# Graph-attention score matmuls moved to float32r with a two-part split of the neighbour term, and SBUF rows and constants repacked to make room

A Trainium2 kernel in raw Bass, reviewed for correctness before it was run.

## The reference

~~~python
import numpy as np
import jax
import jax.numpy as jnp
def _softmax(x, axis=-1):
    return jax.nn.softmax(x, axis=axis)
def _gelu(x):
    return jax.nn.gelu(x, approximate=True)
def _silu(x):
    return jax.nn.silu(x)
def _sigmoid(x):
    return jax.nn.sigmoid(x)
def _layernorm(x, axis=-1, eps=1e-05):
    m = jnp.mean(x, axis=axis, keepdims=True)
    v = jnp.var(x, axis=axis, keepdims=True)
    return (x - m) / jnp.sqrt(v + eps)
def _scatter_add(tgt, idx, src, axis=0):
    return tgt.at[idx].add(src)
def _segment_sum(src, seg, n):
    return jax.ops.segment_sum(src, seg, n)
kernel_name = 'mk_adj_ffn_d2_adj_r2_1b211c'
def setup_inputs(seed: int=0):
    np.random.seed(seed)
    _w = jnp.asarray
    def _rec_inputs():
        import jax
        import jax.numpy as jnp
        _gk = jax.random.key(seed)
        x = 7.22e-05 + 1 * jax.random.normal(jax.random.fold_in(_gk, 1), (32, 256, 256), jnp.float32)
        _w = (1.0 + jnp.arange(256, dtype=jnp.float32)) ** (-0.5)
        _w = _w / _w.mean()
        _pij = jnp.clip(0.0625 * _w[:, None] * _w[None, :], 0.0, 1.0)
        _a = jax.random.uniform(jax.random.fold_in(_gk, 2), (32, 256, 256)) < _pij
        adj = _a.astype(jnp.int32)
        return (x, adj)
    x, adj = _rec_inputs()
    def _L0_gnn_setup():
        import jax, jax.numpy as jnp
        import numpy as np
        EMBED_DIM = 256
        N_HEADS = 8
        HEAD_DIM = EMBED_DIM // N_HEADS
        NEG_INF = -1000000000.0
        key = jax.random.key(seed)
        ks = jax.random.split(key, 10)
        bs, n_agents = (64, 128)
        inputs = jax.random.normal(ks[0], (bs, n_agents, EMBED_DIM), dtype=jnp.float32)
        adj = jax.random.randint(ks[1], (bs, n_agents, n_agents), 0, 2, dtype=jnp.int32)
        s = 1.0 / np.sqrt(EMBED_DIM)
        Wq = jax.random.normal(ks[2], (EMBED_DIM, EMBED_DIM), dtype=jnp.float32) * s
        Wk = jax.random.normal(ks[3], (EMBED_DIM, EMBED_DIM), dtype=jnp.float32) * s
        Wv = jax.random.normal(ks[4], (EMBED_DIM, EMBED_DIM), dtype=jnp.float32) * s
        Wo = jax.random.normal(ks[5], (EMBED_DIM, EMBED_DIM), dtype=jnp.float32) * s
        bq = jnp.zeros((EMBED_DIM,), jnp.float32)
        bk = jnp.zeros((EMBED_DIM,), jnp.float32)
        bv = jnp.zeros((EMBED_DIM,), jnp.float32)
        bo = jnp.zeros((EMBED_DIM,), jnp.float32)
        return {'inputs': inputs, 'adj': adj, 'Wq': Wq, 'bq': bq, 'Wk': Wk, 'bk': bk, 'Wv': Wv, 'bv': bv, 'Wo': Wo, 'bo': bo}
    _L0_gnn_all = _L0_gnn_setup()
    _L0_gnn_in = {k: v for k, v in _L0_gnn_all.items() if k in ('Wq', 'bq', 'Wk', 'bk', 'Wv', 'bv', 'Wo', 'bo')}
    del _L0_gnn_all
    def _L0_ffn_setup():
        import jax, jax.numpy as jnp
        import numpy as np
        INPUT_SIZE = 256
        HIDDEN_SIZE = 256
        key = jax.random.key(seed)
        ks = jax.random.split(key, 9)
        B, T, I, H = (64, 256, INPUT_SIZE, HIDDEN_SIZE)
        scale = 1.0 / np.sqrt(I + H)
        x = jax.random.normal(ks[0], (B, T, I), dtype=jnp.float32)
        def lin(kw, kb):
            W = jax.random.uniform(kw, (I + H, H), minval=-scale, maxval=scale, dtype=jnp.float32)
            b = jax.random.uniform(kb, (H,), minval=-scale, maxval=scale, dtype=jnp.float32)
            return (W, b)
        W_f, b_f = lin(ks[1], ks[2])
        W_i, b_i = lin(ks[3], ks[4])
        W_c, b_c = lin(ks[5], ks[6])
        W_o, b_o = lin(ks[7], ks[8])
        return {'x': x, 'W_f': W_f, 'b_f': b_f, 'W_i': W_i, 'b_i': b_i, 'W_c': W_c, 'b_c': b_c, 'W_o': W_o, 'b_o': b_o}
    _L0_ffn_all = _L0_ffn_setup()
    _L0_ffn_in = {k: v for k, v in _L0_ffn_all.items() if k in ('W_f', 'b_f', 'W_i', 'b_i', 'W_c', 'b_c', 'W_o', 'b_o')}
    del _L0_ffn_all
    def _L1_gnn_setup():
        import jax, jax.numpy as jnp
        import numpy as np
        L = 3
        D = 256
        B, N = (8, 512)
        EPS = 1e-05
        def layernorm(x, gamma, beta):
            mu = jnp.mean(x, axis=-1, keepdims=True)
            var = jnp.var(x, axis=-1, keepdims=True)
            return (x - mu) * jax.lax.rsqrt(var + EPS) * gamma + beta
        key = jax.random.key(seed)
        ks = jax.random.split(key, 12)
        s = 1.0 / np.sqrt(D)
        node_features = jax.random.normal(ks[0], (B, N, D), dtype=jnp.float32)
        adjacency_matrix = jax.random.randint(ks[1], (B, N, N), 0, 2, dtype=jnp.int32)
        return {'node_features': node_features, 'adjacency_matrix': adjacency_matrix, 'attn_w': jax.random.normal(ks[2], (L, 2 * D), dtype=jnp.float32) * (1.0 / np.sqrt(2 * D)), 'attn_b': jax.random.normal(ks[3], (L,), dtype=jnp.float32) * 0.01, 'W1': jax.random.normal(ks[4], (L, D, 4 * D), dtype=jnp.float32) * s, 'b1': jnp.zeros((L, 4 * D), dtype=jnp.float32), 'W2': jax.random.normal(ks[5], (L, 4 * D, D), dtype=jnp.float32) * (1.0 / np.sqrt(4 * D)), 'b2': jnp.zeros((L, D), dtype=jnp.float32), 'g1': jnp.ones((L, D), dtype=jnp.float32), 'beta1': jnp.zeros((L, D), dtype=jnp.float32), 'g2': jnp.ones((L, D), dtype=jnp.float32), 'beta2': jnp.zeros((L, D), dtype=jnp.float32)}
    _L1_gnn_all = _L1_gnn_setup()
    _L1_gnn_in = {k: v for k, v in _L1_gnn_all.items() if k in ('attn_w', 'attn_b', 'W1', 'b1', 'W2', 'b2', 'g1', 'beta1', 'g2', 'beta2')}
    del _L1_gnn_all
    def _L1_ffn_setup():
        import jax, jax.numpy as jnp
        import numpy as np
        FP8_MAX = 448.0
        K, N = (256, 256)
        key = jax.random.key(seed)
        kx, kw = jax.random.split(key)
        x = jax.random.normal(kx, (8, 4096, K), dtype=jnp.float32)
        weight = jax.random.normal(kw, (K, N), dtype=jnp.float32) * 0.02
        return {'x': x, 'weight': weight}
    _L1_ffn_all = _L1_ffn_setup()
    _L1_ffn_in = {k: v for k, v in _L1_ffn_all.items() if k in ('weight',)}
    del _L1_ffn_all
    return {'x': x, 'adj': adj, 'L0_gnn_Wq': _L0_gnn_in['Wq'], 'L0_gnn_bq': _L0_gnn_in['bq'], 'L0_gnn_Wk': _L0_gnn_in['Wk'], 'L0_gnn_bk': _L0_gnn_in['bk'], 'L0_gnn_Wv': _L0_gnn_in['Wv'], 'L0_gnn_bv': _L0_gnn_in['bv'], 'L0_gnn_Wo': _L0_gnn_in['Wo'], 'L0_gnn_bo': _L0_gnn_in['bo'], 'L0_ffn_W_f': _L0_ffn_in['W_f'], 'L0_ffn_b_f': _L0_ffn_in['b_f'], 'L0_ffn_W_i': _L0_ffn_in['W_i'], 'L0_ffn_b_i': _L0_ffn_in['b_i'], 'L0_ffn_W_c': _L0_ffn_in['W_c'], 'L0_ffn_b_c': _L0_ffn_in['b_c'], 'L0_ffn_W_o': _L0_ffn_in['W_o'], 'L0_ffn_b_o': _L0_ffn_in['b_o'], 'L1_gnn_attn_w': _L1_gnn_in['attn_w'], 'L1_gnn_attn_b': _L1_gnn_in['attn_b'], 'L1_gnn_W1': _L1_gnn_in['W1'], 'L1_gnn_b1': _L1_gnn_in['b1'], 'L1_gnn_W2': _L1_gnn_in['W2'], 'L1_gnn_b2': _L1_gnn_in['b2'], 'L1_gnn_g1': _L1_gnn_in['g1'], 'L1_gnn_beta1': _L1_gnn_in['beta1'], 'L1_gnn_g2': _L1_gnn_in['g2'], 'L1_gnn_beta2': _L1_gnn_in['beta2'], 'L1_ffn_weight': _L1_ffn_in['weight']}
def reference(x, adj, L0_gnn_Wq, L0_gnn_bq, L0_gnn_Wk, L0_gnn_bk, L0_gnn_Wv, L0_gnn_bv, L0_gnn_Wo, L0_gnn_bo, L0_ffn_W_f, L0_ffn_b_f, L0_ffn_W_i, L0_ffn_b_i, L0_ffn_W_c, L0_ffn_b_c, L0_ffn_W_o, L0_ffn_b_o, L1_gnn_attn_w, L1_gnn_attn_b, L1_gnn_W1, L1_gnn_b1, L1_gnn_W2, L1_gnn_b2, L1_gnn_g1, L1_gnn_beta1, L1_gnn_g2, L1_gnn_beta2, L1_ffn_weight):
    import jax
    import jax.numpy as jnp
    def _L0_gnn_ref(inputs, adj, Wq, bq, Wk, bk, Wv, bv, Wo, bo):
        import jax, jax.numpy as jnp
        import numpy as np
        EMBED_DIM = 256
        N_HEADS = 8
        HEAD_DIM = EMBED_DIM // N_HEADS
        NEG_INF = -1000000000.0
        bs, n, _ = inputs.shape
        q = (inputs @ Wq + bq).reshape(bs, n, N_HEADS, HEAD_DIM)
        k = (inputs @ Wk + bk).reshape(bs, n, N_HEADS, HEAD_DIM)
        v = (inputs @ Wv + bv).reshape(bs, n, N_HEADS, HEAD_DIM)
        logits = jnp.einsum('bqhd,bkhd->bhqk', q, k) / np.sqrt(HEAD_DIM)
        mask = (adj > 0)[:, None, :, :]
        logits = jnp.where(mask, logits, NEG_INF)
        attn = jax.nn.softmax(logits, axis=-1)
        out = jnp.einsum('bhqk,bkhd->bqhd', attn, v).reshape(bs, n, EMBED_DIM)
        out = out @ Wo + bo
        return jax.nn.relu(out)
    def _L0_ffn_ref(x, W_f, b_f, W_i, b_i, W_c, b_c, W_o, b_o):
        import jax, jax.numpy as jnp
        import numpy as np
        INPUT_SIZE = 256
        HIDDEN_SIZE = 256
        B, T, I = x.shape
        H = W_f.shape[1]
        h0 = jnp.zeros((B, H), dtype=x.dtype)
        c0 = jnp.zeros((B, H), dtype=x.dtype)
        def step(carry, x_t):
            h_prev, c_prev = carry
            combined = jnp.concatenate((x_t, h_prev), axis=1)
            f_t = jax.nn.sigmoid(combined @ W_f + b_f)
            i_t = jax.nn.sigmoid(combined @ W_i + b_i)
            c_tilde = jnp.tanh(combined @ W_c + b_c)
            c_t = f_t * c_prev + i_t * c_tilde
            o_t = jax.nn.sigmoid(combined @ W_o + b_o)
            h_t = o_t * jnp.tanh(c_t)
            return ((h_t, c_t), h_t)
        _, hs = jax.lax.scan(step, (h0, c0), jnp.swapaxes(x, 0, 1))
        return jnp.swapaxes(hs, 0, 1)
    def _L1_gnn_ref(node_features, adjacency_matrix, attn_w, attn_b, W1, b1, W2, b2, g1, beta1, g2, beta2):
        import jax, jax.numpy as jnp
        import numpy as np
        L = 3
        D = 256
        B, N = (8, 512)
        EPS = 1e-05
        def layernorm(x, gamma, beta):
            mu = jnp.mean(x, axis=-1, keepdims=True)
            var = jnp.var(x, axis=-1, keepdims=True)
            return (x - mu) * jax.lax.rsqrt(var + EPS) * gamma + beta
        n = adjacency_matrix.shape[-1]
        mask = adjacency_matrix.astype(jnp.float32) + jnp.eye(n, dtype=jnp.float32) > 0
        x = node_features
        d = x.shape[-1]
        for l in range(attn_w.shape[0]):
            si = x @ attn_w[l, :d]
            sj = x @ attn_w[l, d:]
            scores = si[:, :, None] + sj[:, None, :] + attn_b[l]
            scores = jnp.where(scores >= 0, scores, 0.2 * scores)
            scores = jnp.where(mask, scores, -jnp.inf)
            attn = jax.nn.softmax(scores, axis=-1)
            agg = jnp.einsum('bij,bjd->bid', attn, x)
            h = layernorm(x + agg, g1[l], beta1[l])
            ff = jax.nn.gelu(h @ W1[l] + b1[l], approximate=False) @ W2[l] + b2[l]
            x = layernorm(h + ff, g2[l], beta2[l])
        return x
    def _L1_ffn_ref(x, weight):
        import jax, jax.numpy as jnp
        import numpy as np
        FP8_MAX = 448.0
        K, N = (256, 256)
        B, S, _ = x.shape
        x2d = x.reshape(-1, K)
        x_amax = jnp.max(jnp.abs(x2d))
        x_scale = FP8_MAX / jnp.maximum(x_amax, 1e-12)
        x_fp8 = jnp.clip(x2d * x_scale, -FP8_MAX, FP8_MAX).astype(jnp.float8_e4m3fn)
        w_amax = jnp.max(jnp.abs(weight))
        w_scale = FP8_MAX / jnp.maximum(w_amax, 1e-12)
        w_fp8 = jnp.clip(weight.T * w_scale, -FP8_MAX, FP8_MAX).astype(jnp.float8_e4m3fn)
        res = jnp.matmul(x_fp8.astype(jnp.float32), w_fp8.astype(jnp.float32).T)
        out = res * (1.0 / x_scale * (1.0 / w_scale))
        return out.reshape(B, S, N).astype(x.dtype)
    x = x + _L0_gnn_ref(_layernorm(x, axis=-1), adj, L0_gnn_Wq, L0_gnn_bq, L0_gnn_Wk, L0_gnn_bk, L0_gnn_Wv, L0_gnn_bv, L0_gnn_Wo, L0_gnn_bo)
    x = x + _L0_ffn_ref(_layernorm(x, axis=-1), L0_ffn_W_f, L0_ffn_b_f, L0_ffn_W_i, L0_ffn_b_i, L0_ffn_W_c, L0_ffn_b_c, L0_ffn_W_o, L0_ffn_b_o)
    x = x + _L1_gnn_ref(_layernorm(x, axis=-1), adj, L1_gnn_attn_w, L1_gnn_attn_b, L1_gnn_W1, L1_gnn_b1, L1_gnn_W2, L1_gnn_b2, L1_gnn_g1, L1_gnn_beta1, L1_gnn_g2, L1_gnn_beta2)
    x = x + _L1_ffn_ref(_layernorm(x, axis=-1), L1_ffn_weight)
    return x
_drawn_inputs = setup_inputs
def setup_inputs(seed=0):
    import zlib
    import numpy as np
    out = dict(_drawn_inputs(seed))
    spreads = {'L0_gnn_bq': (0.0, 0.355),
     'L0_gnn_bk': (0.0, 2.0),
     'L0_gnn_bv': (0.0, 0.1),
     'L0_gnn_bo': (0.0, 0.1),
     'L1_gnn_b1': (0.0, 0.1),
     'L1_gnn_b2': (0.0, 0.1),
     'L1_gnn_g1': (1.0, 0.2),
     'L1_gnn_beta1': (0.0, 0.1),
     'L1_gnn_g2': (1.0, 0.2),
     'L1_gnn_beta2': (0.0, 0.1)}
    factors = {'L0_ffn_W_f': 5.04,
     'L0_ffn_b_f': 58.8,
     'L0_ffn_W_i': 3.014,
     'L0_ffn_b_i': 51.448,
     'L0_ffn_W_o': 3.03,
     'L0_ffn_b_o': 47.338,
     'L1_gnn_attn_b': 64.0}
    for name, (base, spread) in spreads.items():
        noise = np.random.default_rng([zlib.crc32(name.encode()), seed]).standard_normal(out[name].shape)
        drawn = base * np.exp(spread * noise) if base else spread * noise
        out[name] = jnp.asarray(drawn.astype(out[name].dtype))
    for name, factor in factors.items():
        out[name] = (out[name] * factor).astype(out[name].dtype)
    return out
~~~

## The kernel before

This version passed the check below.

Parts that the change does not touch are left out, as marked.

~~~python
from contextlib import ExitStack
import numpy as np
import concourse.bass as bass
from concourse import mybir
F32 = mybir.dt.float32
BF16 = mybir.dt.bfloat16
I32 = mybir.dt.int32
ALU = mybir.AluOpType
ACT = mybir.ActivationFunctionType
AX = mybir.AxisListType
P = 128
B, N, D = 32, 256, 256
NT = N // P
KC = D // P
H, HD = 8, 32
HG = P // HD
L = 3
FF = 4 * D
MC = FF // P
EPS = 1e-5
MASKED = -1e30
GATES = 4
Q = 4
HQ = D // Q
SEG = 8
# ... lines 26 to 33 left out
def constants(nc, t):
    with ExitStack() as ctx:
        cleared = ctx.enter_context(nc.semaphore("cleared"))
        made = ctx.enter_context(nc.semaphore("made"))
        with nc.Block() as block:
            @block.gpsimd
            def _(pool):
                pool.memset(t.ident[:, :], 0.0).then_inc(cleared, 1)
                pool.memset(t.ones[:, :], 1.0)
                pool.memset(t.power[:, :], -0.5)
# ... lines 44 to 51 left out
def attention_phase(nc, t, a):
    with ExitStack() as ctx:
        def sb(name, shape, dt=F32):
            return ctx.enter_context(nc.sbuf_tensor("a_" + name, shape, dt))
        def ps(name):
            return ctx.enter_context(nc.psum_tensor("a_" + name, [P, 512], F32))
        def sem(name):
            return ctx.enter_context(nc.semaphore("a_" + name))
# ... lines 60 to 94 left out
        with nc.Block() as block:
# ... lines 96 to 113 left out
            def _(pool):
                def rsqrt1(b):
                    pool.wait_ge(mv1_done, b + 1)
                    pool.tensor_tensor(veps1[:, :, 0], mv1[:, :, 1], t.eps[:, :], ALU.add).then_inc(veps1_done, 1)
                    pool.wait_ge(veps1_done, b + 1)
                    pool.tensor_tensor(rstd1[:, :, 0], veps1[:, :, 0], t.power[:, :], ALU.pow).then_inc(rstd1_done, 1)
                def rsqrt2(b):
                    pool.wait_ge(mv2_done, b + 1)
                    pool.tensor_tensor(veps2[:, :, 0], mv2[:, :, 1], t.eps[:, :], ALU.add).then_inc(veps2_done, 1)
                    pool.wait_ge(veps2_done, b + 1)
                    pool.tensor_tensor(rstd2[:, :, 0], veps2[:, :, 0], t.power[:, :], ALU.pow).then_inc(rstd2_done, 1)
                rsqrt1(0)
                rsqrt1(1)
# ... lines 127 to 179 left out
            def _(dve):
# ... lines 181 to 190 left out
                def masks(b):
                    after(dve, scores_ps, b * H)
                    dve.tensor_scalar(mask[:, :], adj[:, :, :].rearrange("p t n -> p (t n)"), 0.0, MASKED,
                                      ALU.is_le, ALU.mult).then_inc(mask_done, 1)
                def moments1(b):
                    alone(dve, x_in, b * 16 + 16, passed)
# ... lines 197 to 215 left out
                def largest(b, h):
                    dve.wait_ge(scores_ps, b * H + h + 1)
                    dve.tensor_reduce(nmax[:, h, :], score_bank[h % 2][:, :].rearrange("p (t k) -> p t k", t=NT), AX.X,
                                      ALU.max, negate=True).then_inc(max_done, 1)
                def odd_out(b, h):
                    dve.wait_ge(turned_ps, b * H + h + 1)
                    after(dve, heads_ps, b * 2 + h // HG)
                    dve.tensor_copy(probsT[h % HG][:, :, :], turn_bank[1][:, :]).then_inc(odd_done, 1)
                def heads_out(b, g):
# ... lines 225 to 227 left out
                    dve.wait_ge(rden_done, b * 2 + g + 1)
                    dve.tensor_tensor(outT[:, g, :], head_bank[:, 0:N], rden[:, :], ALU.mult).then_inc(heads_done, 1)
                def residual(b):
                    dve.wait_ge(proj_ps, b + 1)
# ... lines 232 to 236 left out
                    dve.scalar_tensor_tensor(out=t.x[:, b, :, :], in0=gated[:, :, :], scalar=0.0, in1=t.x[:, b, :, :],
                                             op0=ALU.max, op1=ALU.add).then_inc(x_done, 1)
                def moments2(b):
                    alone(dve, x_done, b + 1, passed)
# ... lines 241 to 291 left out
                dve.wait_ge(rows_in, 4 * 16)
                dve.tensor_scalar(bqs_col[:, :], bq_col[:, :], HD ** -0.5, None, ALU.mult).then_inc(bqs_done, 1)
                graph(0, False, True)
                with dve.Fori(1, B - 1) as b:
# ... lines 296 to 302 left out
            def _(pe):
# ... lines 304 to 313 left out
                def turn_xn2(b):
                    pe.wait_ge(xn2_done, b + 1)
                    pe.wait_ge(even_done, (H // 2) * (min(b + 2, B) if isinstance(b, int) else b + 2))
                    turn(turn_bank[0], xn2).then_inc(xn2T_ps, 1)
                def queries(b, m):
# ... lines 319 to 434 left out
def lstm_phase(nc, t, a, hidden):
    with ExitStack() as ctx:
        def sb(name, shape, dt=F32):
            return ctx.enter_context(nc.sbuf_tensor("l_" + name, shape, dt))
        def sem(name):
            return ctx.enter_context(nc.semaphore("l_" + name))
# ... lines 441 to 448 left out
        gate_bank, o_bank = ([ctx.enter_context(nc.psum_tensor(f"l_{n}{i}", [P, 512], F32)) for i in range(2)] for n in "GO")
        CELL = 3
# ... lines 451 to 457 left out
        STEPS = 2 * SEG
        names = ("f", "i", "c", "o")
        n_weights = 16 * (GATES + GATES * KC * Q + GATES * Q)
        with nc.Block() as block:
            @block.sync
            def _(sp):
                for g, n in enumerate(names):
# ... lines 465 to 467 left out
                    for j in range(Q):
                        part = slice(j * B, (j + 1) * B)
                        for c in range(KC):
                            sp.dma_start(wh[part, c, g, :], rows[j, c]).then_inc(weights_in, 16)
                        sp.dma_start(bias[part, g, :], b[j * HQ:(j + 1) * HQ].partition_broadcast(B)).then_inc(weights_in, 16)
                with sp.Fori(0, N // STEPS) as s:
                    for half in range(2):
# ... lines 475 to 487 left out
            def _(pe):
                def step(n, u):
# ... lines 490 to 505 left out
                    for bank, gates, done in parts:
                        multiply(bank, gates, hT, wh, True).then_inc(done, 1)
                pe.sem_inc(xt_free, 2)
                pe.wait_ge(weights_in, n_weights)
# ... lines 510 to 527 left out
            def _(dve):
                def step(s, u):
# ... lines 530 to 533 left out
                    dve.wait_ge(cand_done, n + 1)
                    dve.tensor_tensor(fresh[:, :], fi[:, 1, :], cand[:, :], ALU.mult).then_inc(fresh_done, 1)
                    dve.wait_ge(fresh_done, n + 1)
                    dve.tensor_tensor(cell[:, :], kept[:, :], fresh[:, :], ALU.add).then_inc(cell_done, 1)
                    if u % SEG == 0:
                        dve.wait_ge(stored[half], s * Q * 16)
                    dve.wait_ge(og_done, n + 1)
                    dve.wait_ge(tanh_done, n + 1)
                    dve.tensor_tensor(hs[half][:, u % SEG, :], og[:, :], tanh_c[:, :], ALU.mult).then_inc(h_done, 1)
                    dve.wait_ge(h_done, n + 1)
                    dve.transpose(hT[:, :, :], hs[half][:, u % SEG, :]).then_inc(hT_done, 1)
# ... lines 545 to 549 left out
def gnn_phase(nc, t, a, hidden):
    with ExitStack() as ctx:
        def sb(name, shape, dt=F32):
            return ctx.enter_context(nc.sbuf_tensor("g_" + name, shape, dt))
        def ps(name):
            return ctx.enter_context(nc.psum_tensor("g_" + name, [P, 512], F32))
        def sem(name):
            return ctx.enter_context(nc.semaphore("g_" + name))
        small, used = sb("small", [P, 96]), []
        def tiny(*shape):
            n, at = int(np.prod(shape)), sum(used)
            used.append(n)
            part = small[:, at:at + n]
            return part if len(shape) == 1 else part.rearrange("p (t w) -> p t w", w=shape[1])
        w1, w2 = sb("w1", [P, KC, FF]), sb("w2", [P, MC, D])
        aw, aw_first = sb("aw", [P, 2, D]), sb("aw_first", [P, 2, D])
        g1_row, beta1_row, b2_row, g2_row, beta2_row = (
            sb(n, [P, D]) for n in ("g1_row", "beta1_row", "b2_row", "g2_row", "beta2_row"))
        g1_col, beta1_col, b1_col, ab_cols = tiny(KC), tiny(KC), tiny(MC), tiny(L)
        warm = tiny(NT)
        diag = sb("diag", [P, NT, P])
        own, top, lead = tiny(NT), tiny(NT), tiny(NT)
        most, shift, shift2 = tiny(NT), tiny(NT), tiny(NT)
        probs = sb("probs", [P, NT, N])
        total, rtotal = tiny(NT), tiny(NT)
        probsT = sb("probsT", [P, NT, N])
        r1, h, hT = sb("r1", [P, NT, D]), sb("h", [P, NT, D]), sb("hT", [P, KC, N])
        steep = r1
        product, entered_junk = r1, probs
        hs = probsT
        act1 = sb("act1", [P, MC, N])
        r2 = sb("r2", [P, NT, D])
        stats1, mv1, veps1, rstd1 = (tiny(NT, w) for w in (6, 2, 1, 1))
        stats3, mv3, veps3, rstd3 = (tiny(NT, w) for w in (6, 2, 1, 1))
        stats2, mv2, veps2, rstd2 = (tiny(NT, w) for w in (6, 2, 1, 1))
        score_bank, turn_bank, agg_bank, ff_bank = ps("S"), ps("T"), ps("A"), ps("F")
        hidden_bank = [ps(f"H{q}") for q in range(MC // 2)]
        NB = MC // 2
        att_in, net_in, finish_in = sem("att_in"), sem("net_in"), sem("finish_in")
        ATT_IN, NET_IN, FINISH_IN = 5 * 16, 2 * 16, 2 * 16
        w1_in, aw_in, aw_first_in, hs_in = sem("w1_in"), sem("aw_in"), sem("aw_first_in"), sem("hs_in")
        (entered_x, entered_stats, entered_mv, entered_veps, entered_rstd, entered_nodes, entered_product,
         entered_pair) = (sem("entered_" + n) for n in ("x", "stats", "mv", "veps", "rstd", "nodes", "product", "pair"))
        left_x, left_stats, left_mv, left_veps, left_rstd, left_nodes, left_most = (
            sem("left_" + n) for n in ("x", "stats", "mv", "veps", "rstd", "nodes", "most"))
        pair_done, nodes_done = sem("pair_done"), sem("nodes_done")
        (diag_done, scores_ps, own_done, top_done, lead_done, most_done, shift_done, exp_done, probs_done,
         rtotal_done, turned_ps, turned_done, agg_ps, r1_done, stats1_done, mv1_done, veps1_done, rstd1_done,
         norm1_done, hg_done, h_done, hT_ps, hT_done, hidden_ps, gelu_done, ff_ps, r2_done, stats2_done,
         mv2_done, veps2_done, rstd2_done, norm2_done, scaled_done, product_done) = (sem(n) for n in (
            "diag_done", "scores_ps", "own_done", "top_done", "lead_done", "most_done", "shift_done", "exp_done",
            "probs_done", "rtotal_done", "turned_ps", "turned_done", "agg_ps", "r1_done", "stats1_done", "mv1_done",
            "veps1_done", "rstd1_done", "norm1_done", "hg_done", "h_done", "hT_ps", "hT_done",
            "hidden_ps", "gelu_done", "ff_ps", "r2_done", "stats2_done", "mv2_done", "veps2_done", "rstd2_done",
            "norm2_done", "scaled_done", "product_done"))
        rows_done, warm_done = sem("rows_done"), sem("warm_done")
        def walk(eng, start, body, end):
            start((0, 0))
            body((0, 1), (0, 0), None, 2)
            with eng.Fori(1, B - 2) as b:
                body((0, b + 1), (0, b), (0, b - 1), b + 2)
            body((0, B - 1), (0, B - 2), (0, B - 3), None)
            for l in range(1, L):
                body((l, 0), (l - 1, B - 1), (l - 1, B - 2), None)
                body((l, 1), (l, 0), (l - 1, B - 1), None)
                with eng.Fori(1, B - 1) as b:
                    body((l, b + 1), (l, b), (l, b - 1), None)
            body(None, (L - 1, B - 1), (L - 1, B - 2), None)
            end((L - 1, B - 1))
        passed = sem("passed")
        with nc.Block() as block:
            @block.sync
            def _(sp):
                def load_hidden(e):
                    sp.dma_start(hs[:, :, :], hidden[e].rearrange("(t p) d -> p t d", p=P)).then_inc(hs_in, 16)
                load_hidden(0)
                sp.dma_start(aw_first[:, :, :], a["L1_gnn_attn_w"][0].rearrange("(s d) -> s d", s=2).partition_broadcast(P)
                             ).then_inc(aw_first_in, 16)
                sp.dma_start(ab_cols[:, :], a["L1_gnn_attn_b"].partition_broadcast(P)).then_inc(aw_first_in, 16)
                for l in range(L):
                    after(sp, hidden_ps, l * B * NB)
                    sp.dma_start(w1[:, :, :], a["L1_gnn_W1"][l].rearrange("(c p) n -> p c n", p=P)).then_inc(w1_in, 16)
                    after(sp, h_done, l * B)
                    after(sp, hT_done, l * B)
                    row = lambda name, dst, done: sp.dma_start(dst[:, :], a[name][l].partition_broadcast(P)).then_inc(done, 16)
                    row("L1_gnn_g1", g1_row, att_in)
                    row("L1_gnn_beta1", beta1_row, att_in)
                    row("L1_gnn_b2", b2_row, att_in)
                    with nc.allow_non_contiguous_dma(reason="columns"):
                        sp.dma_start(g1_col[:, :], a["L1_gnn_g1"][l].rearrange("(c p) -> p c", p=P)).then_inc(att_in, 16)
                        sp.dma_start(beta1_col[:, :], a["L1_gnn_beta1"][l].rearrange("(c p) -> p c", p=P)).then_inc(att_in, 16)
                    after(sp, ff_ps, l * B)
                    sp.dma_start(w2[:, :, :], a["L1_gnn_W2"][l].rearrange("(c p) n -> p c n", p=P)).then_inc(net_in, 16)
                    with nc.allow_non_contiguous_dma(reason="columns"):
                        sp.dma_start(b1_col[:, :], a["L1_gnn_b1"][l].rearrange("(c p) -> p c", p=P)).then_inc(net_in, 16)
                    after(sp, nodes_done, l * B)
                    row("L1_gnn_g2", g2_row, finish_in)
                    row("L1_gnn_beta2", beta2_row, finish_in)
                    if l < L - 1:
                        after(sp, pair_done, l * B)
                        sp.dma_start(aw[:, :, :], a["L1_gnn_attn_w"][l + 1].rearrange("(s d) -> s d", s=2
                                     ).partition_broadcast(P)).then_inc(aw_in, 16)
                    if l == 0:
                        sp.wait_ge(entered_x, 1)
                        load_hidden(1)
                        with sp.Fori(2, B) as e:
                            sp.wait_ge(agg_ps, e - 1)
                            load_hidden(e)
            @block.gpsimd
            def _(pool):
                def rsqrt1(l, b):
                    n = l * B + b
                    pool.wait_ge(mv1_done, n + 1)
                    pool.tensor_tensor(veps1[:, :, 0], mv1[:, :, 1], t.eps[:, :], ALU.add).then_inc(veps1_done, 1)
                    pool.wait_ge(veps1_done, n + 1)
                    pool.tensor_tensor(rstd1[:, :, 0], veps1[:, :, 0], t.power[:, :], ALU.pow).then_inc(rstd1_done, 1)
                def residual(l, b):
                    n = l * B + b
                    if isinstance(b, int) and b == 0:
                        pool.wait_ge(att_in, (l + 1) * ATT_IN)
                        pool.tensor_tensor(beta1_row[:, :], beta1_row[:, :], b2_row[:, :], ALU.add).then_inc(rows_done, 1)
                    pool.wait_ge(norm1_done, n + 1)
                    after(pool, r2_done, n)
                    for it in range(NT):
                        last = pool.tensor_tensor(h[:, it, :], r1[:, it, :], g1_row[:, :], ALU.mult)
                    last.then_inc(hg_done, 1)
                def residual_end(l, b):
                    n = l * B + b
                    pool.wait_ge(hg_done, n + 1)
                    pool.wait_ge(rows_done, l + 1)
                    for it in range(NT):
                        last = pool.tensor_tensor(h[:, it, :], h[:, it, :], beta1_row[:, :], ALU.add)
                    last.then_inc(h_done, 1)
                def rsqrt2(l, b):
                    n = l * B + b
                    pool.wait_ge(mv2_done, n + 1)
                    pool.tensor_tensor(veps2[:, :, 0], mv2[:, :, 1], t.eps[:, :], ALU.add).then_inc(veps2_done, 1)
                    pool.wait_ge(veps2_done, n + 1)
                    pool.tensor_tensor(rstd2[:, :, 0], veps2[:, :, 0], t.power[:, :], ALU.pow).then_inc(rstd2_done, 1)
                def scale(l, b):
                    n = l * B + b
                    pool.wait_ge(norm2_done, n + 1)
                    pool.wait_ge(finish_in, (l + 1) * FINISH_IN)
                    for it in range(NT):
                        last = pool.tensor_tensor(r2[:, it, :], r2[:, it, :], g2_row[:, :], ALU.mult)
                    last.then_inc(scaled_done, 1)
                def move(l, b):
                    n = l * B + b
                    pool.wait_ge(scaled_done, n + 1)
                    for it in range(NT):
                        last = pool.tensor_tensor(t.nodes[:, b, it, :], r2[:, it, :], beta2_row[:, :], ALU.add)
                    last.then_inc(nodes_done, 1)
                def enter(e):
                    pool.wait_ge(hs_in, e * 16 + 16)
                    pool.tensor_tensor(t.x[:, e, :, :], t.x[:, e, :, :], hs[:, :, :], ALU.add).then_inc(entered_x, 1)
                def rsqrt_entered(e):
                    pool.wait_ge(entered_mv, e + 1)
                    pool.tensor_tensor(veps3[:, :, 0], mv3[:, :, 1], t.eps[:, :], ALU.add).then_inc(entered_veps, 1)
                    pool.wait_ge(entered_veps, e + 1)
                    pool.tensor_tensor(rstd3[:, :, 0], veps3[:, :, 0], t.power[:, :], ALU.pow).then_inc(entered_rstd, 1)
                def leave(b):
                    pool.wait_ge(nodes_done, (L - 1) * B + b + 1)
                    pool.tensor_tensor(t.x[:, b, :, :], t.x[:, b, :, :], t.nodes[:, b, :, :], ALU.add).then_inc(left_x, 1)
                def rsqrt_left(b):
                    pool.wait_ge(left_mv, b + 1)
                    pool.tensor_tensor(veps3[:, :, 0], mv3[:, :, 1], t.eps[:, :], ALU.add).then_inc(left_veps, 1)
                    pool.wait_ge(left_veps, b + 1)
                    pool.tensor_tensor(rstd3[:, :, 0], veps3[:, :, 0], t.power[:, :], ALU.pow).then_inc(left_rstd, 1)
                def start(at):
                    for e in range(2):
# ... lines 720 to 749 left out
            def _(act):
                def attend(l, b):
                    n = l * B + b
                    after(act, warm_done, n)
                    act.activation(warm[:, :], t.eps[:, :], ACT.Exp).then_inc(warm_done, 1)
                    act.wait_ge(shift_done, n + 1)
                    after(act, turned_ps, n)
                    after(act, hT_ps, n)
                    after(act, hg_done, n)
                    for it in range(NT):
                        act.activation(probs[:, it, :], score_bank[:, it * N:(it + 1) * N], ACT.Exp, bias=shift[:, it:it + 1])
                        last = act.activation(steep[:, it, :], score_bank[:, it * N:(it + 1) * N], ACT.Exp,
                                              bias=shift2[:, it:it + 1], scale=0.2)
                    last.then_inc(exp_done, 1)
# ... lines 764 to 772 left out
                        last.then_inc(gelu_done, 1)
                def body(ahead, now, behind, entering):
                    if ahead:
                        attend(*ahead)
                    feed(*now)
                walk(act, lambda at: attend(*at), body, lambda at: None)
            @block.vector
            def _(dve):
                def as_neighbour(l, b):
                    n = l * B + b
                    pair = t.pair[:, b, :, :]
                    if l == 0:
                        dve.wait_ge(entered_pair, b + 1)
                    else:
                        dve.wait_ge(pair_done, n - B + 1)
                    after(dve, scores_ps, n)
                    for it in range(NT):
                        last = dve.tensor_scalar(diag[:, it, :], t.ident[:, :], pair[:, it, 1:2], None, ALU.mult)
                    last.then_inc(diag_done, 1)
                def largest(l, b):
                    n = l * B + b
                    dve.tensor_scalar(own[:, :], t.pair[:, b, :, 0], ab_cols[:, l:l + 1], None, ALU.add).then_inc(own_done, 1)
                    dve.wait_ge(scores_ps, n + 1)
                    dve.tensor_reduce(top[:, :], score_bank[:, :].rearrange("p (t k) -> p t k", t=NT), AX.X,
                                      ALU.max).then_inc(top_done, 1)
                    dve.wait_ge(top_done, n + 1)
                    dve.wait_ge(own_done, n + 1)
                    dve.tensor_tensor(lead[:, :], top[:, :], own[:, :], ALU.add).then_inc(lead_done, 1)
                    dve.wait_ge(lead_done, n + 1)
                    dve.scalar_tensor_tensor(out=most[:, :], in0=lead[:, :], scalar=0.2, in1=lead[:, :], op0=ALU.mult,
                                             op1=ALU.max).then_inc(most_done, 1)
                    dve.wait_ge(most_done, n + 1)
                    after(dve, exp_done, n)
                    dve.tensor_tensor(shift[:, :], own[:, :], most[:, :], ALU.subtract)
                    dve.scalar_tensor_tensor(out=shift2[:, :], in0=own[:, :], scalar=0.2, in1=most[:, :], op0=ALU.mult,
                                             op1=ALU.subtract).then_inc(shift_done, 1)
                def larger(l, b):
                    n = l * B + b
                    dve.wait_ge(exp_done, n + 1)
                    for it in range(NT):
                        last = dve.scalar_tensor_tensor(out=probs[:, it, :], in0=probs[:, it, :], scalar=1.0,
                                                        in1=steep[:, it, :], op0=ALU.mult, op1=ALU.max,
                                                        accum_out=total[:, it:it + 1])
                    last.then_inc(probs_done, 1)
                    dve.wait_ge(probs_done, n + 1)
                    dve.reciprocal(rtotal[:, :], total[:, :]).then_inc(rtotal_done, 1)
                def turned(l, b):
# ... lines 820 to 822 left out
                    if l == 0:
                        dve.wait_ge(entered_x, min(b + 2, B) if isinstance(b, int) else b + 2)
                    dve.tensor_copy(probsT[:, :, :], turn_bank[:, :]).then_inc(turned_done, 1)
                def norm1(l, b, meanwhile):
# ... lines 827 to 850 left out
                    dve.wait_ge(hT_ps, n + 1)
                    dve.wait_ge(att_in, (l + 1) * ATT_IN)
                    after(dve, hidden_ps, n * NB)
                    for c in range(KC):
# ... lines 855 to 857 left out
                def feed(l, b):
# ... lines 859 to 862 left out
                    dve.tensor_tensor(r2[:, :, :], ff_bank[:, :].rearrange("p (t d) -> p t d", t=NT), h[:, :, :],
                                      ALU.add).then_inc(r2_done, 1)
                    alone(dve, r2_done, n + 1, passed)
                    for it in range(NT):
# ... lines 867 to 888 left out
                def next_pair(l, b):
                    n = l * B + b
                    dve.wait_ge(nodes_done, n + 1)
                    dve.wait_ge(aw_in, (l + 1) * 16)
                    dve.wait_ge(entered_pair, b + 1) if l == 0 else dve.wait_ge(pair_done, n - B + 1)
                    pairs(b, aw, product, product_done, pair_done, n)
                def moments_entered(e):
# ... lines 896 to 922 left out
                def norm_left(b):
# ... lines 924 to 929 left out
                    dve.tensor_reduce(t.mosts[:, bass.ds(b, 1)], t.nodes[:, b, :, :], AX.XY, ALU.max,
                                      apply_absolute_value=True).then_inc(left_most, 1)
                def start(at):
                    dve.wait_ge(aw_first_in, 2 * 16)
# ... lines 934 to 942 left out
                def body(ahead, now, behind, entering):
# ... lines 944 to 964 left out
                    def meanwhile():
                        if entering is not None:
                            pair_entered(entering)
                        if leaving:
# ... lines 969 to 972 left out
                        meanwhile()
                def end(at):
                    feed(*at)
                    norm2(*at)
                    moments_left(at[1])
                    norm_left(at[1])
                walk(dve, start, body, end)
            @block.tensor
            def _(pe):
                def scores(l, b):
                    n = l * B + b
                    pe.wait_ge(diag_done, n + 1)
                    after(pe, exp_done, n)
                    pe.matmul(score_bank[:, :], t.identb[:, :], t.gmask[:, b, :], start=True, stop=False,
                              skip_group_check=True)
                    for it in range(NT):
                        for jt in range(NT):
                            last = pe.matmul(score_bank[:, it * N + jt * P:it * N + (jt + 1) * P], t.ones[:, :].broadcast_to((P, P)),
                                             diag[:, jt, :], start=False, stop=True, skip_group_check=True)
                    last.then_inc(scores_ps, 1)
                def turn_probs(l, b):
                    n = l * B + b
                    pe.wait_ge(probs_done, n + 1)
                    after(pe, hT_done, n)
                    for jt in range(NT):
                        for it in range(NT):
                            last = pe.transpose(turn_bank[:, jt * N + it * P:jt * N + (it + 1) * P],
                                                probs[:, it, jt * P:(jt + 1) * P], t.ident[:, :])
                    last.then_inc(turned_ps, 1)
                def aggregate(l, b):
                    n = l * B + b
                    pe.wait_ge(turned_done, n + 1)
                    after(pe, r1_done, n)
                    for it in range(NT):
                        for jt in range(NT):
                            last = pe.matmul(agg_bank[:, it * D:(it + 1) * D], probsT[:, jt, it * P:(it + 1) * P],
                                             t.nodes[:, b, jt, :], start=(jt == 0), stop=(jt == NT - 1))
                    last.then_inc(agg_ps, 1)
                def turn_h(l, b):
# ... lines 1012 to 1066 left out
def last_phase(nc, t, a, out):
    STEP = float(2 ** 20)
    LEAST = 1.5 * 2 ** 14
    EXPONENT, HALF = 0x7F800000, 0x00400000
    U32 = mybir.dt.uint32
    with ExitStack() as ctx:
        def sb(name, shape, dt=F32):
            return ctx.enter_context(nc.sbuf_tensor("q_" + name, shape, dt))
        def sem(name):
            return ctx.enter_context(nc.semaphore("q_" + name))
# ... lines 1077 to 1084 left out
        turn_bank = [ctx.enter_context(nc.psum_tensor(f"q_T{i}", [P, 1024], BF16)) for i in range(2)]
        out_bank = [ctx.enter_context(nc.psum_tensor(f"q_O{i}", [P, 512], F32)) for i in range(2)]
# ... lines 1087 to 1091 left out
        G = B // 2
        with nc.Block() as block:
# ... lines 1094 to 1103 left out
            def _(pool):
                pool.wait_ge(most_done, 2)
                pool.partition_all_reduce(tops[:, :], most[:, :], P, bass.bass_isa.ReduceOp.max).then_inc(tops_done, 1)
                with pool.Fori(0, G) as g:
                    for i in range(2):
                        pool.wait_ge(sum_done[i], g + 1)
                        pool.wait_ge(turned_ps[i], g)
                        pool.tensor_tensor(xq[i][:, :, :], total[i][:, :, :], step_of[i][:, :, :], ALU.subtract).then_inc(xq_done[i], 1)
            @block.scalar
            def _(act):
# ... lines 1114 to 1138 left out
            def _(dve):
                dve.tensor_reduce(most[:, 0:1], t.mosts[:, :], AX.X, ALU.max).then_inc(most_done, 1)
                dve.wait_ge(weight_in, 16)
                dve.tensor_reduce(most[:, 1:2], weight[:, :, :], AX.XY, ALU.max, apply_absolute_value=True).then_inc(most_done, 1)
                dve.wait_ge(tops_done, 1)
                dve.tensor_scalar(floor[:, :], tops[:, :], 1e-12, None, ALU.max).then_inc(math_done, 1)
                dve.wait_ge(math_done, 1)
                dve.reciprocal(inv[:, :], floor[:, :]).then_inc(math_done, 1)
                dve.wait_ge(math_done, 2)
                dve.tensor_scalar(scale[:, :], inv[:, :], FP8_MAX, None, ALU.mult).then_inc(math_done, 1)
                dve.wait_ge(math_done, 3)
                dve.reciprocal(rscale[:, :], scale[:, :]).then_inc(math_done, 1)
                dve.wait_ge(math_done, 4)
                dve.tensor_tensor(oscale[:, 0:1], rscale[:, 0:1], rscale[:, 1:2], ALU.mult).then_inc(math_done, 1)
                dve.wait_ge(math_done, 5)
                dve.tensor_scalar(weight[:, :, :], weight[:, :, :], scale[:, 1:2], FP8_MAX, ALU.mult, ALU.min).then_inc(wchain, 1)
                dve.wait_ge(wchain, 1)
                dve.tensor_scalar(weight[:, :, :], weight[:, :, :], -FP8_MAX, None, ALU.max).then_inc(wchain, 1)
                dve.wait_ge(wchain, 2)
                dve.tensor_scalar(wstep[:, :, :].bitcast(U32), weight[:, :, :].bitcast(U32), EXPONENT, HALF,
                                  ALU.bitwise_and, ALU.bitwise_or).then_inc(wchain, 1)
                dve.wait_ge(wchain, 3)
                dve.tensor_scalar(wstep[:, :, :], wstep[:, :, :], STEP, LEAST, ALU.mult, ALU.max).then_inc(wchain, 1)
                dve.wait_ge(wchain, 4)
                dve.tensor_tensor(wsum[:, :, :], weight[:, :, :], wstep[:, :, :], ALU.add).then_inc(wchain, 1)
                dve.wait_ge(wchain, 5)
                dve.tensor_tensor(wq[:, :, :], wsum[:, :, :], wstep[:, :, :], ALU.subtract).then_inc(wq_done, 1)
                def quantise(g, i):
                    b = g * 2 + i
                    dve.wait_ge(xq_done[i], g)
                    dve.tensor_scalar(val[i][:, :, :], t.nodes[:, b, :, :], scale[:, 0:1], FP8_MAX, ALU.mult,
                                      ALU.min).then_inc(val_done[i], 1)
                    dve.wait_ge(val_done[i], g + 1)
                    dve.tensor_scalar(step_of[i][:, :, :].bitcast(U32), val[i][:, :, :].bitcast(U32), EXPONENT, HALF,
# ... lines 1173 to 1177 left out
                    dve.scalar_tensor_tensor(out=total[i][:, :, :], in0=val[i][:, :, :], scalar=-FP8_MAX,
                                             in1=step_of[i][:, :, :], op0=ALU.max, op1=ALU.add).then_inc(sum_done[i], 1)
                def result(g, i):
                    dve.wait_ge(out_ps[i], g + 1)
                    dve.wait_ge(stored[i], g * 16)
                    dve.scalar_tensor_tensor(out=res[i][:, :, :], in0=out_bank[i][:, :].rearrange("p (t d) -> p t d", t=NT),
                                             scalar=oscale[:, 0:1], in1=t.x[:, g * 2 + i, :, :], op0=ALU.mult,
                                             op1=ALU.add).then_inc(res_done[i], 1)
                for i in range(2):
                    quantise(0, i)
# ... lines 1188 to 1192 left out
                    result(G - 1, i)
class Shared:
    pass
def build_program(nc, a, out):
    hidden = nc.dram_tensor("hidden", (B, N, D), F32, kind="Internal").ap()
    t = Shared()
    with ExitStack() as ctx:
        def sb(name, shape, dt=F32):
            return ctx.enter_context(nc.sbuf_tensor(name, shape, dt))
        t.x = sb("x", [P, B, NT, D])
        t.seq = sb("seq", [P, KC, N, B])
        t.nodes = t.seq[:, :, :, :].rearrange("p c n b -> p (c n b)").rearrange("p (g t d) -> p g t d", g=B, t=NT)
        t.pair = sb("pair", [P, B, NT, 2])
        t.mosts = sb("mosts", [P, B])
        t.gmask = sb("gmask", [P, B, NT * N], BF16)
        t.ident, t.identb, t.ones = sb("ident", [P, P]), sb("identb", [P, P], BF16), sb("ones", [P, 1])
        t.eps, t.power = sb("eps", [P, NT]), sb("power", [P, NT])
        constants(nc, t)
        attention_phase(nc, t, a)
        lstm_phase(nc, t, a, hidden)
        gnn_phase(nc, t, a, hidden)
        last_phase(nc, t, a, out)
_INS = ['x', 'adj', 'L0_gnn_Wq', 'L0_gnn_bq', 'L0_gnn_Wk', 'L0_gnn_bk', 'L0_gnn_Wv', 'L0_gnn_bv', 'L0_gnn_Wo',
        'L0_gnn_bo', 'L0_ffn_W_f', 'L0_ffn_b_f', 'L0_ffn_W_i', 'L0_ffn_b_i', 'L0_ffn_W_c', 'L0_ffn_b_c',
        'L0_ffn_W_o', 'L0_ffn_b_o', 'L1_gnn_attn_w', 'L1_gnn_attn_b', 'L1_gnn_W1', 'L1_gnn_b1', 'L1_gnn_W2',
        'L1_gnn_b2', 'L1_gnn_g1', 'L1_gnn_beta1', 'L1_gnn_g2', 'L1_gnn_beta2', 'L1_ffn_weight']
def kernel(**inputs):
    import numpy as _np
    import concourse.bacc as _bacc
    from concourse import mybir as _mybir
    from concourse.bass_utils import run_bass_kernel_spmd as _run
    nc = _bacc.Bacc("TRN2", target_bir_lowering=False, num_devices=1)
    arrays, args = {}, {}
    for name in _INS:
        x = _np.ascontiguousarray(inputs[name])
        arrays[f"in_{name}_dram"] = x
        args[name] = nc.dram_tensor(f"in_{name}_dram", x.shape, _mybir.dt.from_np(x.dtype), kind="ExternalInput").ap()
    out = nc.dram_tensor("out_0_dram", (B, N, D), F32, kind="ExternalOutput").ap()
# ... lines 1231 to 1234 left out
~~~

## The change

The neighbour term of the graph-attention scores is broadcast by multiplying a ones operand with a diagonal matrix, and that product used full fp32 matmuls. This version splits each neighbour value into a float32r upper part and a float32r remainder, builds one diagonal per part, and accumulates both on top of the mask in the score bank with 256-column float32r matmuls. The doubled `diag` is paid for by dropping `b2_row`. The b2 row is now loaded into `h` for the first layer and into `aw_first` for later layers, both idle at that time, and `eps` and `power` share one tensor.

~~~diff
--- before.py
+++ after.py
@@ -2,8 +2,9 @@
 import numpy as np
 import concourse.bass as bass
 from concourse import mybir
 F32 = mybir.dt.float32
+F32R = mybir.dt.float32r
 BF16 = mybir.dt.bfloat16
 I32 = mybir.dt.int32
 ALU = mybir.AluOpType
 ACT = mybir.ActivationFunctionType
@@ -562,20 +563,22 @@
             part = small[:, at:at + n]
             return part if len(shape) == 1 else part.rearrange("p (t w) -> p t w", w=shape[1])
         w1, w2 = sb("w1", [P, KC, FF]), sb("w2", [P, MC, D])
         aw, aw_first = sb("aw", [P, 2, D]), sb("aw_first", [P, 2, D])
-        g1_row, beta1_row, b2_row, g2_row, beta2_row = (
-            sb(n, [P, D]) for n in ("g1_row", "beta1_row", "b2_row", "g2_row", "beta2_row"))
+        g1_row, beta1_row, g2_row, beta2_row = (sb(n, [P, D]) for n in ("g1_row", "beta1_row", "g2_row", "beta2_row"))
         g1_col, beta1_col, b1_col, ab_cols = tiny(KC), tiny(KC), tiny(MC), tiny(L)
         warm = tiny(NT)
-        diag = sb("diag", [P, NT, P])
+        parts = sb("parts", [P, 2, NT], F32R)
+        upper, lower = parts[:, 0, :], parts[:, 1, :]
+        diag = sb("diag", [P, 2, NT, P], F32R)
         own, top, lead = tiny(NT), tiny(NT), tiny(NT)
         most, shift, shift2 = tiny(NT), tiny(NT), tiny(NT)
         probs = sb("probs", [P, NT, N])
         total, rtotal = tiny(NT), tiny(NT)
         probsT = sb("probsT", [P, NT, N])
         r1, h, hT = sb("r1", [P, NT, D]), sb("h", [P, NT, D]), sb("hT", [P, KC, N])
         steep = r1
+        b2_rows = [h[:, 0, :]] + [aw_first[:, 0, :]] * (L - 1)
         product, entered_junk = r1, probs
         hs = probsT
         act1 = sb("act1", [P, MC, N])
         r2 = sb("r2", [P, NT, D])
@@ -601,8 +604,9 @@
             "probs_done", "rtotal_done", "turned_ps", "turned_done", "agg_ps", "r1_done", "stats1_done", "mv1_done",
             "veps1_done", "rstd1_done", "norm1_done", "hg_done", "h_done", "hT_ps", "hT_done",
             "hidden_ps", "gelu_done", "ff_ps", "r2_done", "stats2_done", "mv2_done", "veps2_done", "rstd2_done",
             "norm2_done", "scaled_done", "product_done"))
+        parts_done = sem("parts_done")
         rows_done, warm_done = sem("rows_done"), sem("warm_done")
         def walk(eng, start, body, end):
             start((0, 0))
             body((0, 1), (0, 0), None, 2)
@@ -633,9 +637,10 @@
                     after(sp, hT_done, l * B)
                     row = lambda name, dst, done: sp.dma_start(dst[:, :], a[name][l].partition_broadcast(P)).then_inc(done, 16)
                     row("L1_gnn_g1", g1_row, att_in)
                     row("L1_gnn_beta1", beta1_row, att_in)
-                    row("L1_gnn_b2", b2_row, att_in)
+                    after(sp, entered_pair, min(l, 1) * B)
+                    row("L1_gnn_b2", b2_rows[l], att_in)
                     with nc.allow_non_contiguous_dma(reason="columns"):
                         sp.dma_start(g1_col[:, :], a["L1_gnn_g1"][l].rearrange("(c p) -> p c", p=P)).then_inc(att_in, 16)
                         sp.dma_start(beta1_col[:, :], a["L1_gnn_beta1"][l].rearrange("(c p) -> p c", p=P)).then_inc(att_in, 16)
                     after(sp, ff_ps, l * B)
@@ -666,18 +671,18 @@
                 def residual(l, b):
                     n = l * B + b
                     if isinstance(b, int) and b == 0:
                         pool.wait_ge(att_in, (l + 1) * ATT_IN)
-                        pool.tensor_tensor(beta1_row[:, :], beta1_row[:, :], b2_row[:, :], ALU.add).then_inc(rows_done, 1)
+                        pool.tensor_tensor(beta1_row[:, :], beta1_row[:, :], b2_rows[l], ALU.add).then_inc(rows_done, 1)
+                        pool.wait_ge(rows_done, l + 1)
                     pool.wait_ge(norm1_done, n + 1)
                     after(pool, r2_done, n)
                     for it in range(NT):
                         last = pool.tensor_tensor(h[:, it, :], r1[:, it, :], g1_row[:, :], ALU.mult)
                     last.then_inc(hg_done, 1)
                 def residual_end(l, b):
                     n = l * B + b
                     pool.wait_ge(hg_done, n + 1)
-                    pool.wait_ge(rows_done, l + 1)
                     for it in range(NT):
                         last = pool.tensor_tensor(h[:, it, :], h[:, it, :], beta1_row[:, :], ALU.add)
                     last.then_inc(h_done, 1)
                 def rsqrt2(l, b):
@@ -784,11 +789,18 @@
                     if l == 0:
                         dve.wait_ge(entered_pair, b + 1)
                     else:
                         dve.wait_ge(pair_done, n - B + 1)
+                    after(dve, parts_done, 2 * n)
+                    dve.tensor_copy(upper[:, :], pair[:, :, 1]).then_inc(parts_done, 1)
+                    dve.wait_ge(parts_done, 2 * n + 1)
+                    dve.tensor_tensor(lower[:, :], pair[:, :, 1], upper[:, :].bitcast(F32), ALU.subtract).then_inc(parts_done, 1)
                     after(dve, scores_ps, n)
-                    for it in range(NT):
-                        last = dve.tensor_scalar(diag[:, it, :], t.ident[:, :], pair[:, it, 1:2], None, ALU.mult)
+                    dve.wait_ge(parts_done, 2 * n + 2)
+                    for k, part in enumerate((upper, lower)):
+                        for it in range(NT):
+                            last = dve.tensor_scalar(diag[:, k, it, :], t.ident[:, :], part[:, it:it + 1].bitcast(F32),
+                                                     None, ALU.mult)
                     last.then_inc(diag_done, 1)
                 def largest(l, b):
                     n = l * B + b
                     dve.tensor_scalar(own[:, :], t.pair[:, b, :, 0], ab_cols[:, l:l + 1], None, ALU.add).then_inc(own_done, 1)
@@ -984,12 +996,12 @@
                     pe.wait_ge(diag_done, n + 1)
                     after(pe, exp_done, n)
                     pe.matmul(score_bank[:, :], t.identb[:, :], t.gmask[:, b, :], start=True, stop=False,
                               skip_group_check=True)
-                    for it in range(NT):
-                        for jt in range(NT):
-                            last = pe.matmul(score_bank[:, it * N + jt * P:it * N + (jt + 1) * P], t.ones[:, :].broadcast_to((P, P)),
-                                             diag[:, jt, :], start=False, stop=True, skip_group_check=True)
+                    for k in range(2):
+                        for it in range(NT):
+                            last = pe.matmul(score_bank[:, it * N:(it + 1) * N], t.ones_r[:, :].broadcast_to((P, P)),
+                                             diag[:, k, :, :], start=False, stop=True, skip_group_check=True)
                     last.then_inc(scores_ps, 1)
                 def turn_probs(l, b):
                     n = l * B + b
                     pe.wait_ge(probs_done, n + 1)
@@ -1204,10 +1216,12 @@
         t.nodes = t.seq[:, :, :, :].rearrange("p c n b -> p (c n b)").rearrange("p (g t d) -> p g t d", g=B, t=NT)
         t.pair = sb("pair", [P, B, NT, 2])
         t.mosts = sb("mosts", [P, B])
         t.gmask = sb("gmask", [P, B, NT * N], BF16)
-        t.ident, t.identb, t.ones = sb("ident", [P, P]), sb("identb", [P, P], BF16), sb("ones", [P, 1])
-        t.eps, t.power = sb("eps", [P, NT]), sb("power", [P, NT])
+        t.ident, t.identb, t.ones_r = sb("ident", [P, P]), sb("identb", [P, P], BF16), sb("ones_r", [P, 1], F32R)
+        t.ones = t.ones_r[:, :].bitcast(F32)
+        small = sb("eps_power", [P, 2, NT])
+        t.eps, t.power = small[:, 0, :], small[:, 1, :]
         constants(nc, t)
         attention_phase(nc, t, a)
         lstm_phase(nc, t, a, hidden)
         gnn_phase(nc, t, a, hidden)
~~~

## The check

The check is the build for the chip, then a run in the instruction-level simulator with its race detector on. The run must end, and the outputs must be finite and agree with the reference within bounds. The ways it can end:

A. it passes
B. a data race: two accesses to the same memory (SBUF, PSUM or DRAM) that nothing orders, a PSUM bank conflict among them
C. a semaphore race: a wait that different increments can meet, or an increment or clear that is not ordered with a wait and can change what the wait sees
D. deadlock or hang: instructions wait on each other for ever, whether the build finds the cycle, the simulator stops, or the run times out
E. NaN or inf turns up in an output or on the way
F. wrong values: finite, but they differ from the reference by more than the check allows
G. a read of memory that was never written or still holds another tile's data, or an access out of bounds
H. the build refuses the kernel: no space, an operand or instruction that the hardware rules do not allow, or a check of the builder such as low-precision accumulation
I. the chip stops the program with an error

## The review, before the run

**float32r operands (least trusted).** `diag`, `upper` and `lower` are all written by Vector instructions with float32r outputs. `t.ones_r` is declared F32R but filled through `t.ones = t.ones_r[:, :].bitcast(F32)` by `pool.memset(t.ones[:, :], 1.0)`. The value 1.0 is exact in any rounding. A build rule demanding that every producer of a float32r operand write float32r would refuse this memset. Nothing shown states such a rule. The zero-step stationary operand was already used in fp32.

**Shapes.** `diag[:, k, :, :]` is 2 × 128 = 256 contiguous columns, and `score_bank[:, it * N:(it + 1) * N]` is 256. Each row block `it` gets both neighbour blocks, as the four old matmuls gave it.

**PSUM.** The bf16 mask matmul with `start=True` covers all 512 columns. The four that follow use `start=False`, so they add. The repeated `stop=True` has no hardware effect (Trainium skill, "PSUM — Partial Sum Buffer"), and `skip_group_check=True` stays. `scores_ps` rises on the last matmul, once per n.

**Numerics.** `upper` is the rounded value, and `pair - upper` is exact in fp32. Multiplying by the identity preserves both parts. Masked entries stay near -1e30.

**parts_done.** There are two increments per n, both from Vector. The waits are 2n (skipped at n = 0), 2n+1 before `lower` reads `upper`, and 2n+2 before the diagonals read either. The total is 192 over 96 graphs, with one incrementing engine in program order.

**Reuse of parts.** The diagonals of n-1 read `upper` and `lower` as scalars, and n overwrites them before its own `after(dve, scores_ps, n)`. `largest` for n-1 waits `scores_ps` at n, which follows `diag_done`. That orders the reuse if `largest` precedes the next `as_neighbour`. The body is hidden, but one `largest` per step before `larger` makes this nearly certain.

**diag.** Rewriting still waits `scores_ps`, so the previous matmuls are done.

**b2 in h, layer 0.** The DMA writes `h[:, 0, :]` and counts in `att_in`. Five DMAs give 80 = `ATT_IN`. Pool waits for 80, adds into `beta1_row`, then runs `pool.wait_ge(rows_done, l + 1)` before it first writes `h`. Vector reads `h` only after Pool's increments.

**b2 in aw_first, layers 1 and 2.** Vector reads `aw_first` for the 32 entered graphs: two in `start`, one with entering 2, and 29 in the loop. SP waits `entered_pair >= 32` before the layer 1 load. For layer 2, SP already waits `h_done >= 64`, after Pool's layer 1 read. At layer 0 `min(l, 1) * B` is 0.

**Deadlock.** SP reaches the new wait only after issuing all hidden loads and waiting for every layer 0 `hidden_ps` and `h_done`. All of layer 0 needed the 32 entered pairs, so the wait is already met.

**rows_done.** Moving the wait from `residual_end` to `residual(l, 0)` still precedes every use of `beta1_row` in that layer.

**Space.** Shared tensors take 165,248 bytes per partition plus the tiny constants. The GNN phase takes 47,488 plus `parts`. `diag` grows by 1,024 and `b2_row` frees 1,024. With 32-byte padding the total is 165,312 + 47,520 = 212,832, against 208 KiB = 212,992 (Trainium skill, "SBUF — State Buffer"). That equals the old total, because merging `eps` and `power` pays for `parts`. The `tiny` pool uses 93 of 96 columns, unchanged.

**Views.** `t.eps`, `t.power` and `t.ones` are now access patterns and are still sliced as `[:, :]`. The scalar operand is bitcast to F32 at the same width. All operands start at partition 0, so quadrants match.

A 62%, B 5%, C 1%, D 1%, E 1%, F 4%, G 1%, H 24%, I 1%.

Forecast: A

## The result

The version passed the check.

## An earlier try

An earlier version of this change failed with a data race:

~~~text
RaceCondition: Single-core race (core 0)
WRITE(g_h) without proper synchronization with prior op READ(g_h) which is Pool instruction #405, but this WRITE is only synchronized with Pool instructions through #403.
Prior Instruction I-2454 :  PL TensorTensor wait:S[g_att_in]>=80 out=[dt.float32@g_beta1_row_set:[[256, 128], [1, 256]]] in=[dt.float32@g_beta1_row_set:[[256, 128], [1, 256]], dt.float32@g_h_set:[[512, 128], [1, 256]]] op=AluOpType.add  update:S[g_rows_done]++1
Current Instruction I-2456 :  PL TensorTensor wait:S[g_norm1_done]>=1 out=[dt.float32@g_h_set:[[512, 128], [1, 256]]] in=[dt.float32@g_r1_set:[[512, 128], [1, 256]], dt.float32@g_g1_row_set:[[256, 128], [1, 256]]] op=AluOpType.mult 
~~~

From that version to this one:

~~~diff
--- before.py
+++ after.py
@@ -667,27 +667,27 @@
                     pool.wait_ge(mv1_done, n + 1)
                     pool.tensor_tensor(veps1[:, :, 0], mv1[:, :, 1], t.eps[:, :], ALU.add).then_inc(veps1_done, 1)
                     pool.wait_ge(veps1_done, n + 1)
                     pool.tensor_tensor(rstd1[:, :, 0], veps1[:, :, 0], t.power[:, :], ALU.pow).then_inc(rstd1_done, 1)
                 def residual(l, b):
                     n = l * B + b
                     if isinstance(b, int) and b == 0:
                         pool.wait_ge(att_in, (l + 1) * ATT_IN)
                         pool.tensor_tensor(beta1_row[:, :], beta1_row[:, :], b2_rows[l], ALU.add).then_inc(rows_done, 1)
+                        pool.wait_ge(rows_done, l + 1)
                     pool.wait_ge(norm1_done, n + 1)
                     after(pool, r2_done, n)
                     for it in range(NT):
                         last = pool.tensor_tensor(h[:, it, :], r1[:, it, :], g1_row[:, :], ALU.mult)
                     last.then_inc(hg_done, 1)
                 def residual_end(l, b):
                     n = l * B + b
                     pool.wait_ge(hg_done, n + 1)
-                    pool.wait_ge(rows_done, l + 1)
                     for it in range(NT):
                         last = pool.tensor_tensor(h[:, it, :], h[:, it, :], beta1_row[:, :], ALU.add)
                     last.then_inc(h_done, 1)
                 def rsqrt2(l, b):
                     n = l * B + b
                     pool.wait_ge(mv2_done, n + 1)
                     pool.tensor_tensor(veps2[:, :, 0], mv2[:, :, 1], t.eps[:, :], ALU.add).then_inc(veps2_done, 1)
                     pool.wait_ge(veps2_done, n + 1)
                     pool.tensor_tensor(rstd2[:, :, 0], veps2[:, :, 0], t.power[:, :], ALU.pow).then_inc(rstd2_done, 1)
~~~

## Which parts matter

Each of these was run through the same check:

- the change without its part at lines 679 to 790 (from `pool.wait_ge(rows_done, l + 1)`) of the kernel before: was refused by the build ("AssertionError: tensor_scalar free size mismatch: AP[0] has 256 elements per partition, AP[1] has 128 elements per partition /   line 985, in _: walk(dve, start, body, end) /   line 611, in walk: start((0, 0))")
- the change without its part at lines 988 to 1209 (from `for it in range(NT):`) of the kernel before: was refused by the build ("AssertionError: ran out of SBUF while allocating tensor g_r2 (dt.float32[128, 2, 256]); need 2048B, have 2016B (base=227328, top=229344) /   line 1243, in kernel: build_program(nc, args, out) /   line 1225, in build_program: gnn_phase(nc, t, a, hidden)")

## Why

**b2 row in `h`, layer 0 (decisive).** `b2_rows[0]` is `h[:, 0, :]`. Pool's `pool.tensor_tensor(beta1_row[:, :], beta1_row[:, :], b2_rows[l], ALU.add)` reads it, and `residual` then overwrites `h` with `r1 * g1_row`. Both instructions are on Pool, but the check does not accept program order.

The earlier try kept `pool.wait_ge(rows_done, l + 1)` in `residual_end`, after those writes. It failed with `WRITE(g_h) without proper synchronization with prior op READ(g_h) which is Pool instruction #405`, ordered only through #403. The write's own wait was `S[g_norm1_done]>=1`, which says nothing about the b2 add.

Moving that one line above the multiplies is the only difference, and this version passes. The Trainium skill, "GPSIMD Engine Reference", says that a Pool instruction's completion does not hold back the next one, but the hazard it reports is a read of partitions that a different core wrote. These two instructions work on the same partitions, so the race is shown by the check and not on a chip. The wait cannot hang, because its increment sits on the instruction just before it. It still precedes every use of `beta1_row` in `residual_end`.

**b2 row in `aw_first`, layers 1 and 2.** The last users of `aw_first` as attention weights are the 32 entered graphs: 2 in `start`, 1 in the first body, 29 in the loop. SP waits `after(sp, entered_pair, min(l, 1) * B)`, which is 32, before the layer 1 load. For layer 2, SP has waited `h_done` at 64, which follows Pool's layer 1 read. A version without the `entered_pair` wait was not run.

**Space.** The left-out run with `eps` and `power` still separate was refused at `g_r2`: `need 2048B, have 2016B (base=227328, top=229344)`. It was 32 bytes short. Two 8-byte rows padded to 32 bytes each, merged into one 16-byte row, give back exactly 32. The full version's base before `r2` is therefore 227,296, and `r2` ends at 229,344, with nothing to spare. The merge is needed to build.

**Shapes.** The other left-out run kept the old `as_neighbour`. `diag[:, it, :]` on the four-dimensional `diag` then spans 256 elements against the identity's 128, and the build refused it. That refusal came before any race check, so that run says nothing about the moved wait.

**Score bank.** The bf16 mask matmul opens all 512 columns with `start=True`. The four float32r matmuls use `start=False`, two 256-column writes for each part, so every column receives mask, upper and lower. A `start=True` on one of the four would drop what its columns already hold, and it would clear the written bits of the whole bank, so a later `start=False` write to the other columns would overwrite as well (not run).

**parts_done.** Two increments per graph over 96 graphs, waited at 2n, 2n+1 and 2n+2, all on Vector. `upper` is finished before `lower` reads it, and both before the diagonals read them. Reuse by the next graph is ordered through hidden lines of the Vector body; the clean race check settles it.

**Numerics.** `pair - upper` recovers what the rounding lost, and the identity multiply keeps each part. The outputs agreed within the bounds. No run without `lower` is shown, so whether the second part is needed, and how much error margin remains, is open. The pass also shows that the build accepts `t.ones_r` filled through an F32 view.

## On a chip

How silicon rounds a value written as float32r, and with what precision it multiplies two such operands, is left open, so the split's accuracy on a chip is unproven. This rests on nothing shown: the code only fixes the dtypes and the two-part sum.

## The review in hindsight

The forecast was right. The deciding step was "then runs `pool.wait_ge(rows_done, l + 1)` before it first writes `h`". The earlier try shows that this one placement separates a race from a pass. The review did not say that the wait is needed although both instructions are on Pool, and its separate `rows_done` paragraph treats the move only as harmless to `beta1_row`.

One figure is off. "212,832, against 208 KiB = 212,992" implies 160 bytes spare. The refusal's `top=229344` and `base=227328` show that the version fits with zero bytes left. The companion argument, that the total equals the old one because merging `eps` and `power` pays for `parts`, is the one that holds.

The 24% on a build refusal reflected the F32-view memset of `t.ones_r`; the review rightly noted that no rule shown forbids it.

## What to carry to other kernels

When a row is parked in a buffer that is idle for now, find the last reader of the parked data and the first writer of the buffer's own data, and require an order between them even when both run on one engine: a semaphore wait or, on one engine, an explicit drain. Moving an existing wait across a write can be the whole difference between a race and a pass. When SBUF is nearly full, count the padded sizes: here merging two tiny rows gave the 32 bytes that let the last tensor fit.
